# A change to a kernel

A Trainium2 kernel in Tile for eight cores. Each change is traced through the code before it is run; then its result is given, and at the end why.

## The reference

~~~python
import numpy as np
import jax
import jax.numpy as jnp
def _softmax(x, axis=-1):
    return jax.nn.softmax(x, axis=axis)
def _gelu(x):
    return jax.nn.gelu(x, approximate=True)
def _silu(x):
    return jax.nn.silu(x)
def _sigmoid(x):
    return jax.nn.sigmoid(x)
def _layernorm(x, axis=-1, eps=1e-05):
    m = jnp.mean(x, axis=axis, keepdims=True)
    v = jnp.var(x, axis=axis, keepdims=True)
    return (x - m) / jnp.sqrt(v + eps)
def _scatter_add(tgt, idx, src, axis=0):
    return tgt.at[idx].add(src)
def _segment_sum(src, seg, n):
    return jax.ops.segment_sum(src, seg, n)
kernel_name = 'mk_seq_postln_d1_jaxref_r4_957358'
def setup_float32(seed: int=0):
    np.random.seed(seed)
    _w = jnp.asarray
    def _L0_attn_setup():
        import jax, jax.numpy as jnp
        import numpy as np
        N_HEAD = 16
        def _rope_cos_sin(T, D):
            half = D // 2
            i = jnp.arange(half, dtype=jnp.float32)
            alpha = 1.0 / 10000.0 ** (2.0 * i / D)
            ang = jnp.arange(T, dtype=jnp.float32)[:, None] * alpha
            return (jnp.cos(ang), jnp.sin(ang))
        def _apply_rope(t, cos, sin):
            half = t.shape[-1] // 2
            xr, xi = (t[..., :half], t[..., half:])
            return jnp.concatenate([xr * cos - xi * sin, xr * sin + xi * cos], axis=-1)
        key = jax.random.key(0)
        ks = jax.random.split(key, 5)
        B, T, C = (4, 512, 256)
        s = 0.02
        x = jax.random.normal(ks[0], (B, T, C), jnp.float32)
        wq = jax.random.normal(ks[1], (C, C), jnp.float32) * s
        wk = jax.random.normal(ks[2], (C, C), jnp.float32) * s
        wv = jax.random.normal(ks[3], (C, C), jnp.float32) * s
        wp = jax.random.normal(ks[4], (C, C), jnp.float32) * s
        zb = jnp.zeros((C,), jnp.float32)
        return {'x': x, 'wq': wq, 'bq': zb, 'wk': wk, 'bk': zb, 'wv': wv, 'bv': zb, 'wp': wp, 'bp': zb}
    _L0_attn_in = _L0_attn_setup()
    def _L0_ffn_setup():
        import jax, jax.numpy as jnp
        import numpy as np
        TOP_K = 8
        NUM_EXPERTS = 32
        HIDDEN = 256
        EXPERT_DIM = 128
        key = jax.random.key(0)
        k1, k2, k3, k4 = jax.random.split(key, 4)
        hidden_states = jax.random.normal(k1, (1, 512, HIDDEN), dtype=jnp.float32)
        gate_w = jax.random.normal(k2, (NUM_EXPERTS, HIDDEN), dtype=jnp.float32) * 0.02
        gate_up_w = jax.random.normal(k3, (NUM_EXPERTS, 2 * EXPERT_DIM, HIDDEN), dtype=jnp.float32) * 0.02
        down_w = jax.random.normal(k4, (NUM_EXPERTS, HIDDEN, EXPERT_DIM), dtype=jnp.float32) * 0.02
        return {'hidden_states': hidden_states, 'gate_w': gate_w, 'gate_up_w': gate_up_w, 'down_w': down_w}
    _L0_ffn_in = _L0_ffn_setup()
    _d = {'L0_attn_x': _L0_attn_in['x'], 'L0_attn_wq': _L0_attn_in['wq'], 'L0_attn_bq': _L0_attn_in['bq'], 'L0_attn_wk': _L0_attn_in['wk'], 'L0_attn_bk': _L0_attn_in['bk'], 'L0_attn_wv': _L0_attn_in['wv'], 'L0_attn_bv': _L0_attn_in['bv'], 'L0_attn_wp': _L0_attn_in['wp'], 'L0_attn_bp': _L0_attn_in['bp'], 'L0_ffn_gate_w': _L0_ffn_in['gate_w'], 'L0_ffn_gate_up_w': _L0_ffn_in['gate_up_w'], 'L0_ffn_down_w': _L0_ffn_in['down_w']}
    _x0 = _d['L0_attn_x']
    _d['L0_attn_x'] = jax.random.normal(jax.random.fold_in(jax.random.key(0), 1), (16, 512, 256), dtype=_x0.dtype)
    del _x0
    return _d
def reference_float32(L0_attn_x, L0_attn_wq, L0_attn_bq, L0_attn_wk, L0_attn_bk, L0_attn_wv, L0_attn_bv, L0_attn_wp, L0_attn_bp, L0_ffn_gate_w, L0_ffn_gate_up_w, L0_ffn_down_w):
    def _L0_attn_ref(x, wq, bq, wk, bk, wv, bv, wp, bp):
        import jax, jax.numpy as jnp
        import numpy as np
        N_HEAD = 16
        def _rope_cos_sin(T, D):
            half = D // 2
            i = jnp.arange(half, dtype=jnp.float32)
            alpha = 1.0 / 10000.0 ** (2.0 * i / D)
            ang = jnp.arange(T, dtype=jnp.float32)[:, None] * alpha
            return (jnp.cos(ang), jnp.sin(ang))
        def _apply_rope(t, cos, sin):
            half = t.shape[-1] // 2
            xr, xi = (t[..., :half], t[..., half:])
            return jnp.concatenate([xr * cos - xi * sin, xr * sin + xi * cos], axis=-1)
        B, T, C = x.shape
        H = N_HEAD
        D = C // H
        def heads(w, b):
            return (x @ w.T + b).reshape(B, T, H, D).transpose(0, 2, 1, 3)
        q, k, v = (heads(wq, bq), heads(wk, bk), heads(wv, bv))
        cos, sin = _rope_cos_sin(T, D)
        q = _apply_rope(q, cos, sin)
        k = _apply_rope(k, cos, sin)
        scale = 1.0 / np.sqrt(D).astype(np.float32)
        att = jnp.einsum('bhtd,bhsd->bhts', q, k) * scale
        causal = jnp.tril(jnp.ones((T, T), bool))
        att = jnp.where(causal, att, jnp.float32(-jnp.inf))
        att = jax.nn.softmax(att, axis=-1)
        y = jnp.einsum('bhts,bhsd->bhtd', att, v)
        y = y.transpose(0, 2, 1, 3).reshape(B, T, C)
        return y @ wp.T + bp
    def _L0_ffn_ref(hidden_states, gate_w, gate_up_w, down_w):
        import jax, jax.numpy as jnp
        import numpy as np
        TOP_K = 8
        NUM_EXPERTS = 32
        HIDDEN = 256
        EXPERT_DIM = 128
        B, S, H = hidden_states.shape
        x = hidden_states.reshape(-1, H)
        logits = x @ gate_w.T
        probs = jax.nn.softmax(logits.astype(jnp.float32), axis=-1)
        top_w, top_idx = jax.lax.top_k(probs, TOP_K)
        top_w = top_w / jnp.sum(top_w, axis=-1, keepdims=True)
        top_w = top_w.astype(x.dtype)
        comb = jnp.sum(jax.nn.one_hot(top_idx, NUM_EXPERTS, dtype=x.dtype) * top_w[..., None], axis=1)
        def body(acc, ws):
            guw, dw, w_e = ws
            gu = x @ guw.T
            g, u = jnp.split(gu, 2, axis=-1)
            y = u * jax.nn.silu(g) @ dw.T
            return (acc + y * w_e[:, None], None)
        init = jnp.zeros_like(x)
        out, _ = jax.lax.scan(body, init, (gate_up_w, down_w, comb.T))
        return out.reshape(B, S, H)
    x = L0_attn_x
    x = _layernorm(x + _L0_attn_ref(x, L0_attn_wq, L0_attn_bq, L0_attn_wk, L0_attn_bk, L0_attn_wv, L0_attn_bv, L0_attn_wp, L0_attn_bp), axis=-1)
    x = _layernorm(x + _L0_ffn_ref(x, L0_ffn_gate_w, L0_ffn_gate_up_w, L0_ffn_down_w), axis=-1)
    return x
_drawn_inputs = setup_float32
def setup_float32(seed=0):
    import zlib
    import numpy as np
    out = dict(_drawn_inputs(seed))
    spreads = {'L0_attn_bq': (0.0, 0.8),
     'L0_attn_bk': (0.0, 0.8),
     'L0_attn_bv': (0.0, 0.1),
     'L0_attn_bp': (0.0, 0.1)}
    factors = {'L0_attn_wq': 8.0,
     'L0_attn_wk': 8.0,
     'L0_attn_wv': 4.666,
     'L0_ffn_gate_w': 8.0,
     'L0_ffn_gate_up_w': 8.0,
     'L0_ffn_down_w': 8.0}
    for name, (base, spread) in spreads.items():
        noise = np.random.default_rng([zlib.crc32(name.encode()), seed]).standard_normal(out[name].shape)
        drawn = base * np.exp(spread * noise) if base else spread * noise
        out[name] = jnp.asarray(drawn.astype(out[name].dtype))
    for name, factor in factors.items():
        out[name] = (out[name] * factor).astype(out[name].dtype)
    return out
def setup_inputs():
    return {k: jnp.asarray(v).astype(jnp.bfloat16) for k, v in setup_float32(0).items()}
def reference(**inputs):
    out = reference_float32(**{k: v.astype(jnp.float32) for k, v in inputs.items()})
    return jax.tree.map(lambda v: v.astype(jnp.bfloat16), out)
~~~

## The kernel

This version passes the check below. Parts that the changes do not touch are left out, as marked.

~~~python
import numpy as np
import ml_dtypes
import concourse.bass as bass
from concourse import mybir
from concourse.kernels.custom_comms.mesh import tile_mesh_allgather_device
F32 = mybir.dt.float32
BF = mybir.dt.bfloat16
ACTF = mybir.ActivationFunctionType
ALU = mybir.AluOpType
AX = mybir.AxisListType
EPS = 1e-5
KAPPA = 0.02 * 16.0
C0 = 13.0
CAP = 64
NC = CAP // 16
Y_BUFS = 2
WARM = False
FR = 63.0 / 128.0
MAGIC = 12582912.0
F16 = mybir.dt.float16
U16 = mybir.dt.uint16
def input_shard_spec():
    return {"L0_attn_x": (("core_a", "core_b", "hbm"), None, None)}
def _tables():
    half = np.arange(8, dtype=np.float64)
    alpha = 1.0 / 10000.0 ** (2.0 * half / 16)
    ang = np.arange(512, dtype=np.float64)[None, :] * alpha[:, None]
    c, s = np.cos(ang), np.sin(ang)
    blk = np.concatenate([c, c, -s, s], 0)
    trig = np.tile(blk, (4, 1)).astype(np.float32)
    expand = np.zeros((128, 256), np.float32)
    for o in range(128):
        h, d = divmod(o, 16)
        base = (h // 4) * 128 + 32 * (h % 4)
        expand[o, base + d] = 1
        expand[o, base + 16 + (d + 8) % 16] = 1
    dq = np.zeros((128, 128), np.float32)
    dk = np.zeros((128, 128), np.float32)
    aq = np.zeros((128, 128), np.float32)
    for i in range(4):
        for d in range(16):
            for r in (d, 16 + d):
                dq[32 * i + r, 32 * i + d] = 0.25
                dk[32 * i + r, 32 * i + d] = 1
        aq[32 * i:32 * i + 32, 32 * i + 16] = -KAPPA / 16.0
    ident = np.eye(128, dtype=np.float32)
    tri = (np.arange(128)[:, None] <= np.arange(128)[None, :]).astype(np.float32)
    tristrict = (np.arange(128)[:, None] < np.arange(128)[None, :]).astype(np.float32)
    ones = np.ones((128, 128), np.float32)
    cb = np.concatenate([ident, tri, expand, dq, dk, aq, tristrict, ones], 1).astype(ml_dtypes.bfloat16)
    krow = np.zeros((128, 1), np.float32)
    krow[16::32] = 1
    p = np.arange(128)
    eoff = np.tile(np.tile(np.arange(32) * CAP + 1, 2)[None, :], (128, 1))
    mask16 = (p[:, None] // 16 == np.arange(8)[None, :])
    rsel = (p[:, None] % 16 == p[None, :] % 16)
    cf = np.concatenate([trig, krow, np.full((128, 4), -0.5), eoff, mask16, rsel], 1).astype(np.float32)
    ia = np.broadcast_to(np.arange(16)[None, :, None], (128, 16, 64)).reshape(128, -1)
    ib = np.broadcast_to(np.arange(NC)[None, :, None] - 64, (128, NC, 64)).reshape(128, -1)
    tk = np.broadcast_to(p[:, None, None] + 128 * np.arange(2)[None, :, None], (128, 2, 32)).reshape(128, -1)
    ch = np.concatenate([ia, ib, tk, rsel], 1).astype(np.float16)
    return cb, cf, ch
def kernel(tc, ins, outs):
    nc = tc.nc
    x, out = ins["L0_attn_x"], outs[0]
    cb_np, cf_np, ch_np = _tables()
    cb_d = nc.inline_tensor(cb_np, name="cb")
    cf_d = nc.inline_tensor(cf_np, name="cf")
    ch_d = nc.inline_tensor(ch_np, name="ch")
    from contextlib import ExitStack, nullcontext
    with ExitStack() as st:
        cp = st.enter_context(tc.tile_pool(name="cp", bufs=1))
        wk_ = st.enter_context(tc.tile_pool(name="wk", bufs=2))
        pp = st.enter_context(tc.tile_pool(name="pp", bufs=3))
        ps_s = st.enter_context(tc.tile_pool(name="ps_s", bufs=2, space=bass.MemoryType.PSUM))
        ps_m = st.enter_context(tc.tile_pool(name="ps_m", bufs=5, space=bass.MemoryType.PSUM))
        ps_y = st.enter_context(tc.tile_pool(name="ps_y", bufs=1, space=bass.MemoryType.PSUM))
        ps_a = ps_m
        warm = cp.tile([128, 512], BF, name="warm")
        nc.vector.memset(warm[:], 0.0)
        wact = cp.tile([128, 8], BF, name="wact")
        nc.scalar.activation(wact[:], warm[:, 0:8], ACTF.Exp)
        for i in range(14):
            ps = ps_m.tile([128, 512], F32, name="mm")
            nc.tensor.matmul(ps[:], warm[:, 0:128], warm[:], start=True, stop=True)
        xT = []
        for b in range(2):
            xT.append(cp.tile([128, 2, 512], BF, name="xT%d" % b))
            if b == 0:
                nc.sync.dma_start_transpose(xT[b][:], x[b])
        cb = cp.tile([128, cb_np.shape[1]], BF, name="cbt")
        nc.scalar.dma_start(cb[:], cb_d[:, :])
        wn = {}
        for n in ("wq", "wk"):
            wn[n] = cp.tile([128, 2, 256], BF, name=n + "n")
            nc.scalar.dma_start(wn[n][:], ins["L0_attn_" + n][:, :].rearrange("(m p) c -> p m c", p=128))
        bcol = cp.tile([128, 3, 2], BF, name="bcol")
        for i, n in enumerate(("bq", "bk", "bv")):
            nc.gpsimd.dma_start(bcol[:, i, :], ins["L0_attn_" + n][:].rearrange("(m p) -> p m", p=128))
        cf = cp.tile([128, cf_np.shape[1]], F32, name="cft")
        nc.scalar.dma_start(cf[:], cf_d[:, :])
        wT = {}
        for n in ("wv", "wp"):
            wT[n] = cp.tile([128, 2, 256], BF, name=n + "T")
            nc.sync.dma_start_transpose(wT[n][:], ins["L0_attn_" + n][:, :])
        nc.sync.dma_start_transpose(xT[1][:], x[1])
        gT = cp.tile([128, 2, 32], BF, name="gT")
        nc.sync.dma_start_transpose(gT[:], ins["L0_ffn_gate_w"][:, :])
        res = cp.tile([128, 8, 256], BF, name="res")
        X = res
        for b in range(2):
            nc.scalar.dma_start(X[:, 4 * b:4 * b + 4, :], x[b].rearrange("(t p) c -> p t c", p=128))
        bpr = cp.tile([128, 256], BF, name="bpr")
        nc.gpsimd.dma_start(bpr[:], ins["L0_attn_bp"][:].unsqueeze(0).to_broadcast([128, 256]))
        ch = cp.tile([128, ch_np.shape[1]], F16, name="cht")
        nc.scalar.dma_start(ch[:], ch_d[:, :])
        guT = cp.tile([128, 2, 8192], BF, name="guT")
        dT = cp.tile([128, 1, 8192], BF, name="dT")
        for i in range(4):
            nc.sync.dma_start_transpose(guT[:, :, i * 2048:(i + 1) * 2048], ins["L0_ffn_gate_up_w"][8 * i:8 * i + 8].rearrange("e r c -> (e r) c"))
            nc.sync.dma_start_transpose(dT[:, :, i * 2048:(i + 1) * 2048], ins["L0_ffn_down_w"][8 * i:8 * i + 8].rearrange("e r c -> (e r) c"))
        o = [0]
        def cut(t, n):
            o[0] += n
            return t[:, o[0] - n:o[0]]
        ident, tri, expand, dq, dk, aq, tris, ones = [cut(cb, n) for n in (128, 128, 256, 128, 128, 128, 128, 128)]
        o[0] = 0
        trig, krow, mhalf, eoff, mask16, rsel = [cut(cf, n) for n in (512, 1, 4, 64, 8, 128)]
        o[0] = 0
        ia, ib, tk, rep16 = [cut(ch, n) for n in (1024, NC * 64, 64, 128)]
        wext = {}
        for n in ("wq", "wk"):
            wext[n] = cp.tile([128, 2, 512], BF, name=n + "x")
            for kc in range(2):
                ps = ps_m.tile([128, 512], F32, name="mm")
                for m in range(2):
                    nc.tensor.matmul(ps[:, m * 256:(m + 1) * 256], wn[n][:, m, kc * 128:(kc + 1) * 128], expand, start=True, stop=True)
                if kc == 0:
                    nc.vector.tensor_copy(wext[n][:, kc, :], ps[:])
                else:
                    nc.scalar.copy(wext[n][:, kc, :], ps[:])
        bext = cp.tile([128, 2, 4], F32, name="bext")
        for i in range(2):
            ps = ps_m.tile([128, 4], F32, name="mm")
            for g in range(4):
                nc.tensor.matmul(ps[:, g:g + 1], expand[:, (g % 2) * 128:(g % 2) * 128 + 128], bcol[:, i, g // 2:g // 2 + 1], start=True, stop=True)
            nc.vector.tensor_copy(bext[:, i, :], ps[:])
        def make_xr():
            bps = ps_m.tile([128, 256], F32, name="mm")
            for kc in range(2):
                nc.tensor.matmul(bps[:], bcol[:, 2, kc:kc + 1].to_broadcast([128, 128]), wT["wp"][:, kc, :], start=kc == 0, stop=kc == 1)
            brow = wk_.tile([128, 256], F32, name="brow", bufs=1)
            nc.vector.tensor_tensor(brow[:], bps[:], bpr[:], ALU.add)
            nc.vector.tensor_copy(BR[0:1, :], brow[0:1, :])
            bhi = wk_.tile([128, 256], BF, name="bhi", bufs=1)
            nc.vector.tensor_copy(bhi[:], brow[:])
            nc.vector.tensor_tensor(BR[32:33, :], brow[32:33, :], bhi[32:33, :], ALU.subtract)
        RL = cp.tile([128, 8, 16], F32, name="RL")
        OV = cp.tile([128, 4], F32, name="OV")
        res2 = cp.tile([128, 528], BF, name="res2")
        BR = cp.tile([128, 256], BF, name="BR")
        nc.gpsimd.memset(BR[:], 0.0)
        z = cp.tile([128, 8, 256], BF, name="z")
        zT = [xT[b][:].rearrange("p k s -> p (k s)").rearrange("p (s k) -> p s k", k=2) for b in range(2)]
        idx1 = [cp.tile([128, 8, 34], U16, name="idx1%d" % b) for b in range(4)]
        idx2 = [cp.tile([128, 2 if b < 3 else 4, 66], U16, name="idx2%d" % b) for b in range(4)]
        for b in range(4):
            nc.gpsimd.memset(idx1[b][:], 0)
            nc.gpsimd.memset(idx2[b][:], 0)
        def ln_stats(src):
            mv = wk_.tile([128, 2], F32, name="mv")
            bs = wk_.tile([128, 6], F32, name="bs")
            nc.vector.bn_stats(bs[:], src)
            nc.vector.bn_aggr(mv[:], bs[:])
            ve = wk_.tile([128, 1], F32, name="ve")
            nc.vector.tensor_scalar(ve[:], mv[:, 1:2], EPS, None, ALU.add)
            rs = wk_.tile([128, 1], F32, name="rs")
            pows.append(nc.gpsimd.tensor_tensor(rs[:], ve[:], mhalf[:, 0:1], ALU.pow))
            return mv, rs
        def ln_apply(dst, src, mv, rs):
            nb = wk_.tile([128, 1], F32, name="nb")
            nc.vector.scalar_tensor_tensor(nb[:], mv[:, 0:1], -1.0, rs[:], ALU.mult, ALU.mult)
            nc.scalar.activation(dst, src, ACTF.Identity, scale=rs[:], bias=nb[:])
        class Urgent:
            def __init__(self, eng):
                self.eng = eng
            def __getattr__(self, name):
                fn = getattr(self.eng, name)
                def call(*a, **k):
                    with tc.high_priority():
                        return fn(*a, **k)
                return call
        hv, hs = Urgent(nc.vector), Urgent(nc.scalar)
        pows = []
        rots, vas, prepped = {}, {}, set()
        def prep(b, safe=False):
            rot = {}
            va = wk_.tile([128, 4, 16, 17], BF, name="va")
            nc.gpsimd.memset(va[:, :, :, 16:17], 1.0)
            rots[b], vas[b] = rot, va
            for i, n in enumerate(("wq", "wk")):
                rot[n] = wk_.tile([128, 4, 512], BF, name="rot" + n)
            items = [(g, i) for g in range(4) for i in range(2)]
            qts = {}
            def proj(n_):
                g, i = items[n_]
                n = ("wq", "wk")[i]
                ps = ps_m.tile([128, 512], F32, name="mm")
                for kc in range(2):
                    nc.tensor.matmul(ps[:], wext[n][:, kc, g * 128:(g + 1) * 128], xT[b][:, kc, :], start=kc == 0, stop=kc == 1)
                qts[n_] = ps
            def mix(n_):
                g, i = items[n_]
                ps = qts[n_]
                qt = wk_.tile([128, 512], BF, name="qt", bufs=3)
                nc.vector.scalar_tensor_tensor(qt[:], ps[:], bext[:, i, g:g + 1], trig, ALU.add, ALU.mult)
                sq = None
                if i == 0 and not safe:
                    sq = wk_.tile([128, 512], BF, name="sq")
                    (nc.vector if b == 0 else nc.gpsimd).tensor_tensor(sq[:], qt[:], qt[:], ALU.mult)
                qts[n_] = (qt, sq)
            def rotate(n_):
                g, i = items[n_]
                qt, sq = qts[n_]
                ps2 = ps_m.tile([128, 512], F32, name="mm")
                if i == 0:
                    nc.tensor.matmul(ps2[:], dq, qt[:], start=True, stop=safe)
                    if not safe:
                        nc.tensor.matmul(ps2[:], aq, sq[:], start=False, stop=True)
                else:
                    nc.tensor.matmul(ps2[:], dk, qt[:], start=True, stop=True)
                qts[n_] = ps2
            def evac(n_):
                g, i = items[n_]
                ps2 = qts.pop(n_)
                if i == 0:
                    nc.scalar.copy(rot["wq"][:, g, :], ps2[:])
                else:
                    nc.scalar.activation(rot["wk"][:, g, :], ps2[:], ACTF.Identity, bias=krow)
            def vproj(t):
                ps = ps_a.tile([128, 256], F32, name="mm")
                for kc in range(2):
                    nc.tensor.matmul(ps[:], xT[b][:, kc, t * 128:(t + 1) * 128], wT["wv"][:, kc, :], start=kc == 0, stop=kc == 1)
                vps[t] = ps
            def vevac(t):
                nc.scalar.copy(va[:, t, :, 0:16], vps.pop(t)[:].rearrange("p (h d) -> p h d", d=16))
            vps = {}
            for n_ in range(11):
                if 0 <= n_ - 3:
                    evac(n_ - 3)
                if 0 <= n_ - 1 < 8:
                    mix(n_ - 1)
                if n_ < 8:
                    proj(n_)
                if 0 <= n_ - 2 < 8:
                    rotate(n_ - 2)
                if n_ % 2 == 1 and n_ < 8:
                    vproj(n_ // 2)
                elif n_ % 2 == 0 and 0 < n_ <= 8:
                    vevac(n_ // 2 - 1)
                yield
            prepped.add(b)
        ready = set()
        started, attended = set(), set()
        def attention(b, safe=False):
            rot, va = rots[b], vas[b]
            units = []
            for q in range(4):
                per = {0: 8, 1: 4, 2: 2, 3: 2}[q]
                for g0 in range(0, 4, per // 2):
                    for r0 in (0, 2):
                        hs = [4 * (g0 + g) + r0 + r for r in range(2) for g in range(per // 2)]
                        units.append((q, hs, g0 == 0 and r0 == 0, g0 + per // 2 == 4 and r0 == 2))
            yps_of = {}
            turn = [0]
            pend = []
            def scores(u):
                q, hs, _, _ = u
                per = len(hs)
                nk = q + 1
                stride = 1024 // per
                half = per // 2
                turn[0] += 1
                if turn[0] % 2 and not eactive:
                    sps = [ps_m.tile([128, 512], F32, name="mm") for d in range(2)]
                else:
                    sps = [ps_s.tile([128, 512], F32, name="s") for d in range(2)]
                for d in range(2):
                    for k in range(half):
                        h = hs[d * half + k]
                        r = 32 * (h % 4)
                        for kb in range(nk):
                            o = k * stride + kb * 128
                            nc.tensor.matmul(sps[d][:, o:o + 128], rot["wk"][r:r + 32, h // 4, kb * 128:(kb + 1) * 128], rot["wq"][r:r + 32, h // 4, q * 128:(q + 1) * 128], start=True, stop=True)
                P = pp.tile([128, per, nk * 128], BF, name="P")
                for d in range(2):
                    nc.scalar.activation(P[:, d * half:(d + 1) * half, :], sps[d][:].rearrange("p (j c) -> p j c", j=half)[:, :, 0:nk * 128], ACTF.Exp, bias=-C0)
                return P
            def mask(u, P):
                q, per = u[0], len(u[1])
                nc.vector.tensor_tensor(P[:, :, q * 128:(q + 1) * 128], P[:, :, q * 128:(q + 1) * 128], tri.unsqueeze(1).to_broadcast([128, per, 128]), ALU.mult)
            def pv(u, P):
                q, hs, first, last = u
                nk = q + 1
                if first:
                    yps_of[q] = ps_y.tile([128, 16, 17], F32, name="yps")
                yps = yps_of[q]
                for j, h in enumerate(hs):
                    for kb in range(nk):
                        nc.tensor.matmul(yps[:, h, :], P[:, j, kb * 128:(kb + 1) * 128], va[:, kb, h, :], start=first and j == 0 and kb == 0, stop=kb == nk - 1, skip_group_check=True)
                if last:
                    tails.append([lambda: finish(q, yps), lambda: tail0(q), lambda: tail0b(q), lambda: tail1(q), lambda: tail1b(q), lambda: tail2(q), lambda: tail3(q), lambda: tail3b(q)])
            def finish(q, yps):
                rl = RL[:, 4 * b + q, :].unsqueeze(2)
                nc.vector.reciprocal(rl, yps[:, :, 16:17])
                ysb = wk_.tile([128, 16, 16], BF, name="ysb")
                nc.vector.tensor_tensor(ysb[:], yps[:, :, 0:16], rl.to_broadcast([128, 16, 16]), ALU.mult)
                hold[q] = ysb
            tails = []
            hold = {}
            def tail0(q):
                ysb = hold[q]
                yTp = ps_a.tile([128, 2, 128], BF, name="mm")
                for kc in range(2):
                    nc.tensor.transpose(yTp[:, kc, :], ysb[:, kc * 8:(kc + 1) * 8, :].rearrange("p h d -> p (h d)"), ident)
                hold[q] = yTp
            def tail0b(q):
                yTp = hold[q]
                yT = wk_.tile([128, 2, 128], BF, name="yT")
                nc.scalar.copy(yT[:], yTp[:])
                hold[q] = yT
            def tail1(q):
                yT = hold[q]
                pr = ps_a.tile([128, 256], F32, name="mm")
                nc.tensor.matmul(pr[:], ident, X[:, 4 * b + q, :], start=True, stop=False)
                nc.tensor.matmul(pr[:], ones, BR[:], start=False, stop=False)
                for kc in range(2):
                    nc.tensor.matmul(pr[:], yT[:, kc, :], wT["wp"][:, kc, :], start=False, stop=kc == 1)
                hold[q] = pr
            def tail1b(q):
                pr = hold[q]
                hold[q] = (pr,) + ln_stats(pr[:])
            def tail2(q):
                pr, mv, rs = hold[q]
                ln_apply(z[:, 4 * b + q, :], pr[:], mv, rs)
            def tail3(q):
                ps = ps_a.tile([128, 2, 128], BF, name="mm")
                for kc in range(2):
                    nc.tensor.transpose(ps[:, kc, :], z[:, 4 * b + q, kc * 128:(kc + 1) * 128], ident)
                hold[q] = ps
            def tail3b(q):
                ps = hold[q]
                nc.scalar.copy(zT[b][:, q * 128:(q + 1) * 128, :].rearrange("p t k -> p k t"), ps[:])
                ready.add(4 * b + q)
            def run_tail():
                run_tail_once()
                if not eactive:
                    run_tail_once()
            def run_tail_once():
                for tl in tails[:2]:
                    with tc.high_priority():
                        tl.pop(0)()
                if tails and not tails[0]:
                    tails.pop(0)
            if safe:
                for q in range(4):
                    yps = ps_y.tile([128, 16, 17], F32, name="yps")
                    nk = q + 1
                    for h in range(16):
                        r, g = 32 * (h % 4), h // 4
                        sp = ps_s.tile([128, 512], F32, name="s")
                        nc.tensor.matmul(sp[:, 0:nk * 128], rot["wq"][r:r + 32, g, q * 128:(q + 1) * 128], rot["wk"][r:r + 32, g, 0:nk * 128], start=True, stop=True)
                        nc.vector.scalar_tensor_tensor(sp[:, q * 128:nk * 128], tris, -1e30, sp[:, q * 128:nk * 128], ALU.mult, ALU.add)
                        nm = wk_.tile([128, 1], F32, name="nm")
                        nc.vector.reduce_max(nm[:], sp[:, 0:nk * 128], AX.X)
                        nc.vector.tensor_scalar(nm[:], nm[:], -1.0, None, ALU.mult)
                        P = pp.tile([128, 512], BF, name="P")
                        nc.scalar.activation(P[:, 0:nk * 128], sp[:, 0:nk * 128], ACTF.Exp, bias=nm[:])
                        pt = ps_m.tile([128, 512], BF, name="mm")
                        for kb in range(nk):
                            nc.tensor.transpose(pt[:, kb * 128:(kb + 1) * 128], P[:, kb * 128:(kb + 1) * 128], ident)
                        PT = pp.tile([128, 512], BF, name="P")
                        nc.vector.tensor_copy(PT[:, 0:nk * 128], pt[:, 0:nk * 128])
                        for kb in range(nk):
                            nc.tensor.matmul(yps[:, h, :], PT[:, kb * 128:(kb + 1) * 128], va[:, kb, h, :], start=h == 0 and kb == 0, stop=kb == nk - 1, skip_group_check=True)
                    finish(q, yps)
                    for f in (tail0, tail0b, tail1, tail1b, tail2, tail3, tail3b):
                        f(q)
                return
            pend = []
            for u in units + [None, None]:
                if pend:
                    mask(*pend[-1]) if u is not None or len(pend) == 2 else None
                if u is not None:
                    started.add(4 * b + u[0] - 1)
                    P = scores(u)
                if len(pend) == 2 or u is None:
                    pv(*pend.pop(0))
                if u is not None:
                    pend.append((u, P))
                run_tail()
                yield
            attended.add(b)
            while tails:
                run_tail()
                yield
        state = {}
        def route(u):
            b, par = u // 2, u % 2
            ps_r, rn = (ps_y, "yps") if u == 3 else (ps_m, "mm")
            st_ = state[u] = {}
            zu = zT[b][:, par * 256:(par + 1) * 256, :]
            lg = ps_r.tile([128, 2, 32], F32, name=rn)
            for t in range(2):
                for kc in range(2):
                    nc.tensor.matmul(lg[:, t, :], zu[:, t * 128:(t + 1) * 128, kc], gT[:, kc, :], start=kc == 0, stop=kc == 1)
            yield
            lgs = wk_.tile([128, 2, 32], F32, name="lgs")
            nc.scalar.copy(lgs[:], lg[:])
            yield
            t8 = wk_.tile([128, 2, 8], F32, name="t8")
            sel = wk_.tile([128, 2, 32], F32, name="sel")
            M = wk_.tile([128, 2, 32], BF, name="M")
            for t in range(2):
                nc.vector.max(t8[:, t, :], lgs[:, t, :])
            for t in range(2):
                nc.vector.match_replace(sel[:, t, :], t8[:, t, :], lgs[:, t, :], -3e38)
            nc.vector.tensor_tensor(M[:], sel[:], lgs[:], ALU.not_equal)
            ls = wk_.tile([128, 2, 32], F32, name="ls")
            nc.vector.tensor_tensor(ls[:], lgs[:], t8[:, :, 0:1].to_broadcast([128, 2, 32]), ALU.subtract)
            yield
            posp = ps_r.tile([128, 64], F32, name=rn)
            nc.tensor.matmul(posp[:], tris, M[:].rearrange("p t e -> p (t e)"), start=True, stop=True)
            ex = wk_.tile([128, 2, 32], F32, name="ex")
            nc.scalar.activation(ex[:], ls[:], ACTF.Exp)
            yield
            pos = wk_.tile([128, 64], F32, name="pos")
            nc.scalar.copy(pos[:], posp[:])
            wm = wk_.tile([128, 2, 32], F32, name="wm")
            nc.vector.tensor_tensor(wm[:], ex[:], M[:], ALU.mult)
            sm = wk_.tile([128, 2], F32, name="sm")
            nc.vector.reduce_sum(sm[:], wm[:], AX.X)
            nc.vector.reciprocal(sm[:], sm[:])
            nc.vector.tensor_tensor(wm[:], wm[:], sm[:].unsqueeze(2).to_broadcast([128, 2, 32]), ALU.mult)
            yield
            c = wk_.tile([128, 64], F32, name="c")
            Mf = M[:].rearrange("p t e -> p (t e)")
            nc.vector.tensor_scalar(c[:], pos[:], 1.0 / 16, -7.5 / 16, ALU.mult, ALU.add)
            nc.vector.tensor_scalar(c[:], c[:], MAGIC, MAGIC, ALU.add, ALU.subtract)
            rm = wk_.tile([128, 64], F16, name="rm")
            nc.vector.scalar_tensor_tensor(rm[:], c[:], -16.0, pos[:], ALU.mult, ALU.add)
            cm = wk_.tile([128, 64], F16, name="cm")
            nc.vector.scalar_tensor_tensor(cm[:], Mf, -64.0, c[:], ALU.mult, ALU.add)
            junk = wk_.tile([128, 64], F32, name="junk")
            nc.vector.scalar_tensor_tensor(junk[:], pos[:], CAP - 0.5, Mf, ALU.is_gt, ALU.mult, accum_out=OV[:, u:u + 1])
            A = wk_.tile([128, 16, 64], F16, name="A")
            nc.vector.tensor_tensor(A[:], ia.rearrange("p (r e) -> p r e", r=16), rm[:].unsqueeze(1).to_broadcast([128, 16, 64]), ALU.is_equal)
            B = wk_.tile([128, NC, 64], F16, name="B")
            nc.vector.tensor_tensor(B[:], ib.rearrange("p (r e) -> p r e", r=NC), cm[:].unsqueeze(1).to_broadcast([128, NC, 64]), ALU.is_equal)
            nc.vector.tensor_tensor(B[:], B[:], tk.unsqueeze(1).to_broadcast([128, NC, 64]), ALU.mult)
            yield
            ip = ps_r.tile([16, 32, 2, NC], F32, name=rn)
            for e in range(32):
                for t in range(2):
                    nc.tensor.matmul(ip[:, e, t, :], A[:, :, t * 32 + e], B[:, :, t * 32 + e], start=e == 0 and t == 0, stop=True, skip_group_check=True)
                if e in (10, 21):
                    yield
            key = wk_.tile([128, 2, 32], F32, name="key")
            keyf = key[:].rearrange("p t e -> p (t e)")
            nc.vector.tensor_tensor(keyf, pos[:], eoff, ALU.add)
            nc.vector.scalar_tensor_tensor(key[:], wm[:], FR, key[:], ALU.mult, ALU.add)
            nc.vector.tensor_tensor(key[:], key[:], M[:], ALU.mult)
            yield
            i16 = wk_.tile([16, 64 * NC], F16, name="i16")
            nc.scalar.copy(i16[:], ip[:].rearrange("p e t c -> p (e t c)"))
            k8 = wk_.tile([128, 2, 8], F32, name="k8")
            for t in range(2):
                nc.vector.max(k8[:, t, :], key[:, t, :])
            s8 = wk_.tile([128, 2, 8], F32, name="s8")
            nc.vector.tensor_scalar(s8[:], k8[:], MAGIC, MAGIC + 1, ALU.add, ALU.subtract)
            w8 = wk_.tile([128, 2, 8], F32, name="w8")
            nc.vector.scalar_tensor_tensor(w8[:], k8[:], -1.0, s8[:], ALU.add, ALU.subtract)
            wb = wk_.tile([128, 2, 8], BF, name="wb", bufs=4)
            nc.vector.tensor_scalar(wb[:], w8[:], 0.5 / FR, None, ALU.mult)
            nh = 1 if u < 3 else 2
            D = wk_.tile([128, nh, 16, 8], F32, name="D")
            m16 = mask16.unsqueeze(1).to_broadcast([128, 16, 8])
            def wide(a):
                return a[:].rearrange("p t j -> p (t j)").unsqueeze(2).to_broadcast([128, 16, 8])
            nc.vector.scalar_tensor_tensor(D[:, 0], wide(s8), 2047.0 if u < 3 else 1023.0, m16, ALU.min, ALU.mult)
            if u == 3:
                sh = wk_.tile([128, 2, 8], F32, name="sh", bufs=1)
                nc.vector.tensor_scalar(sh[:], s8[:], 1024.0, 0.0, ALU.subtract, ALU.max)
                nc.vector.scalar_tensor_tensor(D[:, 1], wide(sh), 1023.0, m16, ALU.min, ALU.mult)
                w2 = wk_.tile([128, 2, 2, 8], BF, name="w2", bufs=1)
                nc.vector.scalar_tensor_tensor(w2[:, 0], s8[:], 1023.5, wb[:], ALU.is_lt, ALU.mult)
                nc.vector.scalar_tensor_tensor(w2[:, 1], s8[:], 1023.5, wb[:], ALU.is_gt, ALU.mult)
                st_["w2"] = w2
            yield
            ipr = ps_r.tile([128, 64 * NC], F32, name=rn)
            nc.tensor.matmul(ipr[:], rep16[0:16, :], i16[:], start=True, stop=True)
            ip2 = ps_r.tile([128, nh * 128], F32, name=rn)
# ... lines 503 to 509 left out
        def new_y():
            return wk_.tile([128, 128 * CAP + 128], BF, name="y", bufs=Y_BUFS)
        routed, halved, done, combined, eactive = set(), set(), set(), set(), set()
        def stream_e():
            xgs, ys = {}, {}
            def gather(u, i):
                if (u, i) in xgs:
                    return
                b, par = u // 2, u % 2
                zu = zT[b][:, par * 256:(par + 1) * 256, :]
                xg = xgs[u, i] = wk_.tile([128, 516, 2], BF, name="xg", bufs=8)
                nc.gpsimd.indirect_copy(xg[:].rearrange("p s k -> p (s k)").bitcast(F32), zu.rearrange("p s k -> p (s k)").bitcast(F32), idx1[u][:, i, 0:33], i_know_this_is_slow=True)
            def gu(u, k):
                xi = xgs[u, k // 2]
                gp = ps_m.tile([128, 2, 2, 128], F32, name="mm")
# ... lines 525 to 532 left out
                th = wk_.tile([128, 2, 128], BF, name="th")
                nc.scalar.activation(th[:], gp[:, 0, :, :], ACTF.Tanh, scale=0.5)
                return gp, th
            def glu(gp, th):
                a1 = wk_.tile([128, 2, 128], BF, name="a1")
                nc.vector.scalar_tensor_tensor(a1[:], th[:], 1.0, gp[:, 0, :, :], ALU.add, ALU.mult)
                h = wk_.tile([128, 2, 128], BF, name="h", bufs=3)
                nc.vector.tensor_tensor(h[:], a1[:], gp[:, 1, :, :], ALU.mult)
                return h
            def down(u, k, h):
                if len(attended) == 2:
                    op = ps_s.tile([128, 2, 2, 2, CAP], F32, name="s")
                else:
                    op = ps_m.tile([128, 2, 2, 2, CAP], F32, name="mm")
                for m in range(2):
                    for v in range(2):
                        e = 2 * k + v
                        nc.tensor.matmul(op[:, m, :, v, :], dT[:, 0, e * 256 + m * 128:e * 256 + (m + 1) * 128], h[:, v, :].rearrange("p (t s) -> p t s", t=2), start=True, stop=True)
                return op
            def store(u, k, op):
                for t in range(2):
                    dst = ys[u][:, t, 2 * k * CAP:(2 * k + 2) * CAP, :].rearrange("p s m -> p m s")
                    nc.scalar.copy(dst, op[:, :, t, :, :].rearrange("p m v s -> p m (v s)"))
# ... lines 556 to 582 left out
        def combine(u):
# ... lines 584 to 586 left out
            def fetch(t, i):
                if i == 0:
                    ygs[t] = wk_.tile([128, 2, 516, 2], BF, name="yg")
                nc.gpsimd.indirect_copy(ygs[t][:, i].rearrange("p s k -> p (s k)").bitcast(F32), y[:, t].rearrange("p s k -> p (s k)").bitcast(F32), idx2[u][:, t, 32 * i:32 * i + 33], i_know_this_is_slow=True)
            def spread(t, i):
                wp_ = ps_a.tile([128, 512], F32, name="mm")
                for j in range(4):
                    nc.tensor.matmul(wp_[:, j * 128:(j + 1) * 128], w8[:, t, 4 * i + j:4 * i + j + 1].to_broadcast([128, 128]), ident, start=True, stop=True)
                wps[i] = wp_
            def weigh(t, i, yw):
                nc.vector.tensor_tensor(yw[:], ygs[t][:, i, 0:512, :], wps[i][:].unsqueeze(2).to_broadcast([128, 512, 2]), ALU.mult)
            fetch(0, 0)
            yield
# ... lines 600 to 602 left out
            for t in range(2):
                yw = [wk_.tile([128, 512, 2], BF, name="yw", bufs=2) for _ in range(2)]
# ... lines 605 to 616 left out
                po = ps_a.tile([128, 2, 128], F32, name="mm")
# ... lines 618 to 628 left out
        def combine_last(u):
            y, w2 = state[u]["y"], state[u]["w2"]
            po = [ps_y.tile([128, 2, 128], F32, name="yps"), ps_a.tile([128, 2, 128], F32, name="mm")]
            for t in range(2):
                nc.tensor.matmul(po[t][:].rearrange("p k c -> p (k c)"), ident, z[:, 2 * u + t, :], start=True, stop=False, skip_group_check=True)
            for h in range(2):
# ... lines 635 to 637 left out
                for t in range(2):
                    yg = wk_.tile([128, 2, 516, 2], BF, name="yg")
# ... lines 640 to 643 left out
                for t in range(2):
                    for i in range(2):
                        wp_ = ps_a.tile([128, 512], F32, name="mm")
                        for j in range(4):
                            nc.tensor.matmul(wp_[:, j * 128:(j + 1) * 128], w2[:, h, t, 4 * i + j:4 * i + j + 1].to_broadcast([128, 128]), ident, start=True, stop=True)
                        yw = wk_.tile([128, 512, 2], BF, name="yw", bufs=2)
                        nc.vector.tensor_tensor(yw[:], ygs[t][:, i, 0:512, :], wp_[:].unsqueeze(2).to_broadcast([128, 512, 2]), ALU.mult)
                        for kc in range(2):
                            for j in range(4):
# ... lines 653 to 659 left out
        every = [nc.dram_tensor("every%d" % b, [8, 128, 1024], BF) for b in range(2)]
        mine = [nc.dram_tensor("mine%d" % b, [128, 1024], BF) for b in range(2)]
        groups = [list(range(8))]
        def send(b):
            nc.sync.dma_start(mine[b][:, :], res[:, 4 * b:4 * b + 4, :].rearrange("p t c -> p (t c)"))
            tile_mesh_allgather_device(tc, every[b][:, :, :], mine[b][:, :], replica_groups=groups)
            for r in range(8):
                eng = nc.sync if r % 2 == 0 else nc.scalar
                eng.dma_start(out[2 * r + b].rearrange("(t p) c -> p t c", p=128), every[b][r].rearrange("p (t c) -> p t c", c=256))
# ... lines 669 to 683 left out
        def local_flag():
            ok = wk_.tile([128, 128], F32, name="ok", bufs=1)
            rlf = RL[:].rearrange("p t h -> p (t h)")
            cnt = wk_.tile([128, 3], F32, name="cnt", bufs=1)
            nc.vector.tensor_scalar(ok[:], rlf, 1e30, None, ALU.is_lt)
            nc.vector.scalar_tensor_tensor(ok[:], rlf, 1e-30, ok[:], ALU.is_gt, ALU.mult, accum_out=cnt[:, 0:1])
            nc.vector.reduce_sum(cnt[:, 1:2], OV[:], AX.X)
            nc.vector.tensor_tensor(cnt[:, 2:3], cnt[:, 1:2], cnt[:, 0:1], ALU.subtract)
            nc.vector.tensor_scalar(res2[:, 512:528], cnt[:, 2:3].to_broadcast([128, 16]), -127.5, None, ALU.is_gt)
        def global_flag(dst):
            fs = wk_.tile([128, 8, 1], F32, name="fs", bufs=1)
            nc.vector.tensor_copy(fs[:], dst[:, :, 512:513])
            f1 = wk_.tile([128, 1], BF, name="f1", bufs=1)
            nc.vector.reduce_max(f1[:], fs[:].rearrange("p r o -> p (r o)"), AX.X)
            fp = ps_a.tile([128, 1], F32, name="mm")
            nc.tensor.matmul(fp[:], ones, f1[:], start=True, stop=True)
            fi = wk_.tile([128, 1], mybir.dt.int32, name="fi", bufs=1)
            nc.vector.tensor_scalar(fi[:], fp[:], 0.5, None, ALU.is_gt)
            return fi
        def safe_moe(b):
            cps = ps_m.tile([32, 512], BF, name="mm")
            for t in range(4):
                lg = ps_a.tile([128, 32], F32, name="mm")
                for kc in range(2):
                    nc.tensor.matmul(lg[:], zT[b][:, t * 128:(t + 1) * 128, kc], gT[:, kc, :], start=kc == 0, stop=kc == 1)
                lgs = wk_.tile([128, 2, 32], F32, name="lgs")
                l0, sel = lgs[:, 0, :], lgs[:, 1, :]
                nc.vector.tensor_copy(l0, lg[:])
                t8 = wk_.tile([128, 2, 8], F32, name="t8")
                nc.vector.max(t8[:, 0, :], l0)
                nc.vector.match_replace(sel, t8[:, 0, :], l0, -3e38)
                nc.vector.tensor_tensor(sel, sel, l0, ALU.not_equal)
                ex = wk_.tile([128, 2, 32], F32, name="ex")
# ... lines 717 to 719 left out
                sm = wk_.tile([128, 2], F32, name="sm")
                nc.vector.reduce_sum(sm[:, 0:1], ex[:, 0, :], AX.X)
                nc.vector.reciprocal(sm[:, 0:1], sm[:, 0:1])
                M = wk_.tile([128, 2, 32], BF, name="M")
                nc.vector.tensor_scalar(M[:, 0, :], ex[:, 0, :], sm[:, 0:1], 0.5, ALU.mult, ALU.mult)
                nc.tensor.transpose(cps[:, t * 128:(t + 1) * 128], M[:, 0, :], ident)
            cT = wk_.tile([128, 512], BF, name="qt", bufs=3)
# ... lines 727 to 732 left out
            for e in range(32):
                gu_ = []
                for m in range(2):
                    p_ = ps_m.tile([128, 512], F32, name="mm")
# ... lines 737 to 739 left out
                wp_ = ps_a.tile([128, 512], F32, name="mm")
                nc.tensor.matmul(wp_[:], ident[:, e:e + 1].to_broadcast([128, 128]), cT[:], start=True, stop=True)
                h = pp.tile([128, 512], BF, name="P")
                nc.scalar.activation(h[:], gu_[0][:], ACTF.Tanh, scale=0.5)
# ... lines 744 to 746 left out
                for m in range(2):
                    op = ps_s.tile([128, 512], F32, name="s")
# ... lines 749 to 751 left out
            for t in range(4):
                ps = ps_a.tile([128, 256], F32, name="mm")
# ... lines 754 to 758 left out
        def recompute():
            for b in range(2):
                nc.sync.dma_start(res[:, 4 * b:4 * b + 4, :], x[b].rearrange("(t p) c -> p t c", p=128))
                ps = ps_m.tile([128, 2, 512], BF, name="mm")
# ... lines 763 to 771 left out
        def drain(*gens, fast=None):
            gens = list(gens)
            while gens:
                for g_ in list(gens):
                    try:
                        next(g_)
                        if g_ is fast:
                            for _ in range(16 if len(attended) == 2 else 1):
                                next(g_)
                    except StopIteration:
                        gens.remove(g_)
        def stream_a():
            yield from attention(0)
            while 1 not in prepped:
                yield
            yield from attention(1)
        def stream_p():
            while 1 not in started:
                yield
            yield from prep(1)
        def stream_r():
            for u in range(4):
                while not {2 * u, 2 * u + 1} <= ready:
                    yield
                if u == 1:
                    nc.sync.dma_start(every[0][0][:, 0:2], cb[:, 0:2])
                yield from route(u)
        flagged, finished = [], set()
        def stream_c():
            for u in range(4):
                while u not in (done if u < 3 else halved) or (u < 3 and u + 1 not in routed):
                    yield
                yield from (combine if u < 3 else combine_last)(u)
                if u == 1:
                    send(0)
                elif u == 2:
                    local_flag()
                    flagged.append(send_unit(2))
                elif u == 3:
                    send_unit(3)
# ... lines 812 to 820 left out
~~~

## The check

Each version is built for the chip and then run in the instruction-level simulator with its race detector on. The run must end, and the outputs must be finite and agree with the reference within bounds. A version can fail by a data race, a semaphore race, a deadlock, NaN or inf, wrong values, a read of memory that it has not written, or a refusal by the build. The simulator fills memory that was never written with NaN and refuses most reads of bytes that still belong to an earlier tile. Tile gives a tile its slot at its first write; tiles of one tag take their slots in the order in which the code first writes them, while other ready work may be reordered; a deadlock over slots is found when the kernel is built. The race detector takes semaphore waits and drains, with what follows from them, as order. Queue order serves between TensorE's matmuls and transposes, except in the row-tile case below; on another engine it does not order a compute instruction's write after an earlier compute instruction's read, whatever the distance. It also counts as data races, when nothing orders them, two engines on one PSUM bank and 32-partition quadrant, reads included; two matmuls from different row tiles of one tiling mode into one bank and quadrant; and two Pool instructions in which different Q7 cores both read or both write the same 16 partitions, the cores being counted from each operand's start partition. A wait on an engine's compute instruction covers its earlier compute instructions. Most reads of SBUF or PSUM bytes last written under another tensor's name are refused, padding included.

## Change 1, to the kernel above

~~~diff
--- before.py
+++ after.py
@@ -10,7 +10,7 @@
 AX = mybir.AxisListType
 EPS = 1e-5
 KAPPA = 0.02 * 16.0
-C0 = 13.0
+C0 = 100.0
 CAP = 64
 NC = CAP // 16
 Y_BUFS = 2
@@ -298,7 +298,7 @@
                 return P
             def mask(u, P):
                 q, per = u[0], len(u[1])
-                nc.vector.tensor_tensor(P[:, :, q * 128:(q + 1) * 128], P[:, :, q * 128:(q + 1) * 128], tri.unsqueeze(1).to_broadcast([128, per, 128]), ALU.mult)
+                nc.vector.scalar_tensor_tensor(P[:, :, q * 128:(q + 1) * 128], P[:, :, q * 128:(q + 1) * 128], 1e-35, tri.unsqueeze(1).to_broadcast([128, per, 128]), ALU.max, ALU.mult)
             def pv(u, P):
                 q, hs, first, last = u
                 nk = q + 1
~~~

### Trace

1. The diff, in order.
   - Hunk 1 sets `C0` to 100.0. It is used once, in `scores`, as `ACTF.Exp, bias=-C0`, which writes `P` (pool `pp`, 3 slots).
   - Hunk 2 turns the `mask` instruction into `scalar_tensor_tensor(P, P, 1e-35, tri, ALU.max, ALU.mult)` over the diagonal block `q*128:(q+1)*128`. It keeps the same engine, tile, slice and shape `[128, per, 128]`. No bank, tag or semaphore is added.

2. Is the new operand set legal? Both tensor inputs, `P` and `tri` (cut from `cb`), are bf16 in SBUF and start at partition 0. The Trainium skill's hang condition for Vector inputs in different quadrants therefore does not arise. The immediate is fp32, and 1e-35 lies above the smallest normal, 1.18e-38, which bf16 shares. Output and first input are the same access pattern, as before, so no partial overlap appears. `mix` uses the same instruction form with a tensor in each place.

3. Is ordering altered? `P` is written by ScalarE, rewritten by VectorE, then read by TensorE in `pv`. The tiles and slices are identical, so the dependencies Tile derives are identical too.

4. What values does Exp now give? `wq` has spread 0.16 over 256 inputs, so q and k elements have spread about 2.6 and |q|² is near 105. `aq` with `krow` adds -0.02|q|², about -2. A score 0.25 q·k has spread near 6.6, with row maxima around 20. The exponent is about s - 102. The threshold 1e-35 equals e^-80.6, so most diagonal entries are floored and most earlier blocks are zero or tiny. The fast-path attention is then almost a uniform mean over the causal part of the diagonal block, which is wrong in itself.

5. Does that produce inf or NaN? In column t of the diagonal block, `tri` is 1 for key p <= t, so key t itself always gives at least 1e-35. The ones column `va[..., 16:17]` makes the row sum l >= 1e-35. In `finish`, `reciprocal` gives at most about 1e35, below 3.4e38. `yps` times `rl` is a weighted mean of v, of ordinary size. Without the max, l would reach zero in many rows; the max closes that. Masked entries are 1e-35 * 0 = 0.

6. Do the later stages stay in bounds on the wrong attention? `pr` adds X and the projection, then layernorm keeps `z` ordinary. Routing positions beyond CAP find no match in `ib`, and `s8` is clamped by `ALU.min` to 2047 (for unit 3, 1023 on each half). `eoff` tops out at 31*64+1, and `ALU.min` caps the indices. Parts of `route` and `stream_e` are left out and are not guessed at.

7. Do the wrong values reach the output? `RL` holds 1/l. `local_flag` counts entries with `rlf < 1e30` and `> 1e-30`. For a floored row l is between 1e-35 and about 1.3e-33, so `rl` lies between about 8e32 and 1e35, and `ok` is 0. One failing entry among a partition's 128 gives cnt[0] <= 127, so cnt[2] >= -127 exceeds -127.5 and the flag becomes 1. `global_flag` takes the maximum over ranks, sums it through `ones`, and sets `fi` to 1. The suspicion of wrong values thus moves on to the fallback.

8. Is the fallback independent of C0? In `prep(safe=True)` only `dq` is applied, so row 16 of `rot["wq"]` is zero. `attention(safe=True)` masks with `tris * -1e30` (key column beyond query row), takes `reduce_max`, and uses `bias=nm[:]`. Neither C0 nor `mask` appears. Each `sp` gets one matmul, from one row tile. `yps` has `start` only at h=0, kb=0, so the other heads' columns find clear bits and overwrite, each accumulating over its own kb. l >= 1 up to rounding, so it stays finite.

9. Does the fallback have its inputs? `recompute` reloads `res` (that is, `X`) from `x`; `xT` was overwritten by `zT`, and a transposing tile `ps` is set up there. `BR`, `wT`, `wext` and `bext` persist. `safe_moe` is dense over 32 experts with no capacity. The rest of `recompute`, the branch on `fi` and the second send are left out; the diff touches none of them, though they now run.

10. Weighing. No new race or illegal operand was found. The fast path is wrong but finite, and its range guard certainly trips. The riskiest change is the 1e35 reciprocal, closed by the max at 1e-35 on the diagonal; the wrong result is replaced because `ALU.is_lt` against 1e30 fails. The forecast is a pass by way of the safe path, with the remaining risk in its unseen lines.

Verdict before the run: it passes the check (chance of passing: 77 in 100).

### Result

The version passed the check.

## Why change 1 passed

A near version produced NaN or inf:

~~~text
concourse.bass_interp.WorkerFailure: Worker process crashed during simulation: 1 (exit code 1), 2 (exit code 1), 3 (exit code 1), 4 (exit code 1), 5 (exit code 1), 6 (exit code 1), 7 (exit code 1), 8 (exit code 1)
Worker 1 raised bass_rust.NonfiniteError: RL_214 has 10560 nonfinite elements, 32.2265625%
(The other workers' errors are in this exception's `raised`, and on stderr.)
~~~

From that version to this one:

~~~diff
--- before.py
+++ after.py
@@ -299,5 +299,5 @@
             def mask(u, P):
                 q, per = u[0], len(u[1])
-                nc.vector.tensor_tensor(P[:, :, q * 128:(q + 1) * 128], P[:, :, q * 128:(q + 1) * 128], tri.unsqueeze(1).to_broadcast([128, per, 128]), ALU.mult)
+                nc.vector.scalar_tensor_tensor(P[:, :, q * 128:(q + 1) * 128], P[:, :, q * 128:(q + 1) * 128], 1e-35, tri.unsqueeze(1).to_broadcast([128, per, 128]), ALU.max, ALU.mult)
             def pv(u, P):
                 q, hs, first, last = u
~~~

With `C0 = 100.0` the exponent is about s - 102, so Exp underflows to zero for most keys. The place where this could break is `finish`: `nc.vector.reciprocal(rl, yps[:, :, 16:17])` turns a zero row sum into inf.

The near version differs only in `mask`, which there multiplied by `tri` without a floor. Its message, `RL_214 has 10560 nonfinite elements`, names the tile that this reciprocal writes. (The printed 32.2265625% implies 32768 elements, while `RL` as declared holds 16384; the message does not explain that.)

Here `1e-35 ... ALU.max, ALU.mult` floors the diagonal block before `tri` is applied. Key t is always allowed for query t, so each row sum is at least about 1e-35 and its reciprocal at most about 1e35, which fits fp32.

Finite is not yet right: the fast path is close to a uniform mean. A floored row whose earlier blocks are zero has a sum of at most about 1.28e-33, so its `rl` is at least about 7.8e32 and fails `ALU.is_lt` against 1e30. One failure leaves at most 127 good entries in a partition, and -127 exceeds -127.5, so the flag rises. The safe path uses `bias=nm[:]` from a row maximum and neither `C0` nor `mask`. The printed code decides this as far as the flag. The branch on `fi` is not printed, so that the safe path's result replaces the fast one is inferred; the pass fits it.

The trace in hindsight. The forecast was right. Step 5 decided it, by bounding the row sum from below through key t; step 7 completed it by showing that the large reciprocal trips the guard.



Recounted: ln(1e-35) is -80.6, 128 times 1e-35 is 1.28e-33, and 31*64+1 is 1985; all agree with the trace. Step 5's remark that without the max "l would reach zero in many rows" is borne out by the near version's message.

Step 9 rested on left-out lines of `recompute` and on the unprinted branch on `fi`; step 6 left parts of `route` and `stream_e` open. The pass settles those doubts for this input in the simulator; a chip run was not run.

To carry over. When a constant softmax shift is made much larger, check that every row sum stays above zero before its reciprocal, then whether the resulting finite but wrong values trip the kernel's range guard and reach a fallback free of that constant.
